# A change to a kernel

A Trainium2 kernel in raw Bass. Each change is traced through the code before it is run; then its result is given, and at the end why.

## The inputs

From the reference program:

~~~python
kernel_name = 'mk_adaln_d1_jaxref_r8_c929d4'
~~~

The reference program's inputs, by name, type and shape:

~~~text
L0_attn_x: float32 [16, 256, 128]
L0_attn_ln1_w: float32 [128]
L0_attn_Wq: float32 [128, 128]
L0_attn_Wk: float32 [128, 128]
L0_attn_Wv: float32 [128, 128]
L0_attn_rel_bias: float32 [32, 16]
L0_attn_scale: float32 [16]
L0_attn_Wo: float32 [128, 128]
L0_attn_ln2_w: float32 [128]
L0_attn_W1: float32 [128, 512]
L0_attn_W2: float32 [512, 128]
L0_ffn_gate_w: float32 [32, 128]
L0_ffn_w1: float32 [32, 128, 96]
L0_ffn_w3: float32 [32, 128, 96]
L0_ffn_w2: float32 [32, 96, 128]
L0_ffn_e_bias: float32 [32]
L0_c: float32 [16, 128]
L0_wmod: float32 [128, 768]
~~~

## The kernel

This version passes the check below. Parts that the changes do not touch are left out, as marked.

~~~python
from contextlib import ExitStack
import math
import numpy as np
import concourse.bass as bass
from concourse import mybir
ALU = mybir.AluOpType
ACT = mybir.ActivationFunctionType
F32 = mybir.dt.float32
BF16 = mybir.dt.bfloat16
I32 = mybir.dt.int32
U32 = mybir.dt.uint32
AX_X = mybir.AxisListType.X
RMAX = bass.bass_isa.ReduceOp.max
P = 128
NB, SEQ, D = 16, 256, 128
TPB = SEQ // P
NT = NB * TPB
# ... lines 18 to 20 left out
NE, TOPK, INNER = 32, 4, 96
# ... lines 22 to 26 left out
HW = SEQ + P
UW = 2 * HW
QH = 4
DW = 144
YROWS = NT * P * TOPK
PARTS = 2
FIRST_PART = 12
NV = PARTS * NE
REGION = max(FIRST_PART, NB - FIRST_PART) * SEQ + P
DUMMY = NV * REGION
XTILES = NT * TOPK + NV
XG = 4
# ... lines 39 to 46 stand in the diff
def bucket_one_hot():
# ... lines 48 to 57 left out
def build(nc, x, ln1_w, Wq, Wk, Wv, rel_bias, scale, Wo, ln2_w, W1, W2, gate_w, w1, w3, w2, e_bias, c, wmod,
          onehot, out):
    ctx = ExitStack()
    with ctx:
        def sb(name, shape, dt=F32):
            return ctx.enter_context(nc.sbuf_tensor(name, shape, dt))
        def sem(name):
            return ctx.enter_context(nc.semaphore(name))
        def dram(name, shape):
            return nc.dram_tensor(name, shape, F32, kind="Internal").ap()
        mod_rows = dram("mod_rows", (NB, 6 * D))
        dist_row = dram("dist_row", (H, RL))
# ... lines 70 to 75 stand in the diff
        rest = sb("rest", [P, P], BF16)
# ... lines 77 to 83 stand in the diff
        w2s = sb("w2s", [P, HID // P, D])
# ... lines 85 to 93 left out
        scT = sb("scT", [P, NB])
# ... lines 95 to 104 stand in the diff
        BIAS = sb("BIAS", [P, UNITS, UW])
# ... lines 106 to 110 left out
        var = sb("var", [P, NT])
        rstd = sb("rstd", [P, NT])
# ... lines 113 to 119 stand in the diff
        QKN = sb("QKN", [P, 2 * TPB * P])
# ... lines 121 to 125 left out
        QKT = YQ[:, NT * D:]
# ... lines 127 to 130 left out
        NARG = 2 * TPB * H + TPB
        arg = sb("arg", [P, NARG])
        rs = sb("rs", [P, NARG])
        nt1 = sb("nt1", [P, NARG])
# ... lines 135 to 141 stand in the diff
        yss = sb("yss", [P, NT])
        YN = sb("YN", [P, TPB, D])
        YNT = sb("YNT", [P, SEQ])
# ... lines 145 to 147 left out
        zt = XH
        hid_flat = [hid[i][:, :, :].rearrange("p c t -> p (c t)") for i in range(2)]
        mrow = hid_flat[1][0:NB, 0:6 * D].rearrange("b (m d) -> b m d", m=6)
# ... lines 151 to 159 stand in the diff
        score = sb("score", [P, TPB, NE])
        sel = sb("sel", [P, TPB, NE])
        top = sb("top", [P, TPB, 8])
        topi = sb("topi", [P, TPB, 8], U32)
        OH = [sb(f"OH{i}", [P, TPB, TOPK, NE], BF16) for i in range(2)]
        OHT = sb("OHT", [P, TPB, TOPK, NE])
# ... lines 166 to 196 stand in the diff
        xg = [PR[i][:, 0:XG * DW].rearrange("p (j w) -> p j w", w=DW) for i in range(4)]
# ... lines 198 to 203 left out
        G = [f[:, i * TPB * TOPK * D:(i + 1) * TPB * TOPK * D].rearrange("p (t k d) -> p t k d", t=TPB, k=TOPK)
# ... lines 205 to 209 left out
        PS = ctx.enter_context(nc.psum_tensor("PS", [P, 8, 512], F32))
        names = """ld_c ld_wm ident_ready ld_x0 ld_x ld_w ld_v ld_b ld_e pool_c pool_s pool_n
# ... lines 212 to 216 left out
            qkt_act qkt_dve qk_done l_ready g_max g_in g_dve exp_done pv_done yt_ready o2_done o3_done o4_done
# ... lines 218 to 227 stand in the diff
            return isinstance(b, int) and b in batches
        def bank(b, n=512, m=0):
            return PS[:, b, m:m + n]
        def pair_of(b, n):
# ... lines 232 to 244 stand in the diff
            eng.sem_inc(s["settled"], 1)
        class Steps:
            def __init__(self, eng, name, start=0, alone=False):
                self.eng, self.sem, self.n, self.at, self.alone = eng, s[name], start, 0, alone
# ... lines 249 to 252 left out
            def wait(self):
                self.eng.wait_ge(self.sem, self.at + self.n)
                if self.alone:
                    settle(self.eng)
# ... lines 257 to 273 left out
        def mean_var(dve, step, r, mean=mean, var=var, tmp=rstd, st1=st1, st2=st2):
# ... lines 275 to 283 left out
        def load_many(engine, table, at, top, n=8):
# ... lines 285 to 296 left out
        def _(sp):
# ... lines 298 to 343 left out
            sp.wait_ge(s["zero_ready"], 1)
# ... lines 345 to 353 stand in the diff
            sp.dma_start(w13v[:, :, 1, :], w3.rearrange("e d i -> d e i")).then_inc(s["ld_e"], 16)
            sp.wait_ge(s["zero_done"], 32)
            sp.wait_ge(s["pad_ready"], 1)
            def zero_behind(first):
                for row in load_many(mybir.EngineType.SP, pads, first, DUMMY):
# ... lines 359 to 365 stand in the diff
            def load_pair(rows, buf):
                for j in range(2 * XG):
# ... lines 368 to 375 stand in the diff
            def load_four(i):
                for pair in range(2):
                    rows = rows_at(i + 2 * pair + 4)
# ... lines 379 to 394 stand in the diff
            for b in range(NB):
                r = b % len(G)
                if b in (0, FIRST_PART):
                    slots = (FIRST_PART if b == 0 else NB) * TPB * TOPK
                    for g in range(SLOTS // 16):
                        sp.wait_ge(s[f"yst{g}"], 16 * 16 * (slots // SLOTS + (1 if g < slots % SLOTS // 16 else 0)))
                if b >= len(G):
                    sp.wait_ge(s[f"g_free{r}"], 1)
                sp.dma_start(G[r].rearrange("p t k d -> p (t k d)"), ysv[b]).then_inc(s[f"g_rows{r}"], 16)
        @block.gpsimd
        def _(pool):
# ... lines 406 to 417 left out
            pool.affine_select(out=rest[:, :], in_=rest[:, :], compare_op=ALU.is_ge, fill=0.0, base=0,
                               pattern=[[-1, P]], channel_multiplier=1)
            pool.memset(onesb[:, :], 1.0)
# ... lines 421 to 430 stand in the diff
            pool.memset(yidx[:, :].bitcast(F32), 0.0)
# ... lines 432 to 435 left out
            pool.memset(pad_row[:, :], 0.0).then_inc(s["zero_ready"], 1)
# ... lines 437 to 443 left out
            def scale_h(b, par):
                pool.wait_ge(s["xh_ready"], b + 1)
                settle(pool)
                pool.tensor_tensor(HB[par][:, :, :], XH[:, :, :], moda[:, bass.ds(b, 1), 1, :].to_broadcast([P, TPB, D]),
                                   ALU.mult).then_inc(s["h_scaled"], 1)
            def shift_h(b, par):
                pool.wait_ge(s["h_scaled"], b + 1)
                settle(pool)
                pool.tensor_tensor(HB[par][:, :, :], HB[par][:, :, :],
                                   moda[:, bass.ds(b, 1), 0, :].to_broadcast([P, TPB, D]), ALU.add).then_inc(s["h_ready"], 1)
# ... lines 454 to 571 left out
# ... lines 572 to 579 stand in the diff
                    for t in range(TPB):
                        for k in range(TOPK):
                            pool.indirect_dma_start(
# ... lines 583 to 596 stand in the diff
                            n = (half * groups + q) * YGROUP + j
# ... lines 598 to 606 stand in the diff
# ... lines 607 to 621 left out
            def raw(b, par):
                act.wait_ge(s["qkv_done"], b + 1)
                act.activation(RAW[par][:, :, :], PS[:, PRE:PRE + TPB, 0:3 * D], ACT.Copy).then_inc(s["raw_done"], 1)
# ... lines 625 to 694 left out
            def m_evac(b, n):
                act.wait_ge(s["m_t"], b + 1)
                act.activation(mT[n % 2], bank(0, SEQ), ACT.Copy).then_inc(s["m_tev"], 1)
# ... lines 698 to 708 left out
            def modulated(b, n, at_=4):
# ... lines 710 to 732 stand in the diff
                        for b, n in products:
                            y_squares(b, dust[n % 2])
                    elif not places:
                        for row in rows:
                            normal(*row, k)
                    relu(*batch)
                if places or not products:
                    for batch in rows:
                        normal(*batch, k)
# ... lines 742 to 763 stand in the diff
# ... lines 764 to 770 left out
            def a_T(i, par):
                act.wait_ge(s["at_pe"], i + 1)
                act.wait_ge(s["y_pe"], i + 1)
                act.activation(aT[par][0:INNER, :], PS[0:INNER, 2 + 2 * par, :], ACT.Copy).then_inc(s["at_act"], 1)
            act.sem_inc(s["at_act"], 2)
            def rows_ev(i, par):
                act.wait_ge(s["xt_pe"], i + 1)
                act.activation(xgT[par], bank(par), ACT.Copy).then_inc(s["xg_ev"], 1)
            def clear(n):
                if n < SLOTS // XG * LIVES:
# ... lines 781 to 787 stand in the diff
                    act.activation(yidx[:, m:m + XG].bitcast(F32), zero[:, :].to_broadcast([P, XG]), ACT.Copy
# ... lines 789 to 791 left out
            def step(i):
                if i + 1 < XSTEPS:
                    silu(i + 1, (i + 1) % 2)
                if i + 2 < XSTEPS:
                    rows_ev(i + 2, i % 2)
                a_T(i, i % 2)
                clear(i + 2)
# ... lines 799 to 807 left out
            for b in range(NB):
                act.wait_ge(s["acc_ready"], b + 1)
# ... lines 810 to 813 left out
        def _(pe):
# ... lines 815 to 861 left out
            def pair(b, par, j):
                if j == 0:
                    pe.wait_ge(s["qkt_act"], b + 1)
                if j == 2:
                    pe.wait_ge(s["qkt_dve"], b + 1)
                pe.wait_ge(s["l_ready"], b * UNITS + 2 * j + 2)
                for quad in range(QH):
                    r = slice(quad * QH * HD, (quad + 1) * QH * HD)
                    pe.matmul(bank(S_A + quad, SEQ), KT[par][r, 0:P], QM[par][r, j, :], start=True, stop=True)
                for quad in range(QH):
                    r = slice(quad * QH * HD, (quad + 1) * QH * HD)
                    last = pe.matmul(bank(S_A + quad, P, SEQ), KT[par][r, P:SEQ], QM[par][r, j, P:SEQ],
                                     start=True, stop=True)
                    if quad == 1:
                        last.then_inc(s["qk_done"], 1)
                last.then_inc(s["qk_done"], 1)
            def products(b, par, g, h_done=None):
# ... lines 879 to 1008 left out
            def ranks(b, n):
# ... lines 1010 to 1015 left out
# ... lines 1016 to 1022 stand in the diff
                    ranks(*places[0])
                if products:
                    hidden(*products[0])
                    m_transposes(*products[1])
                    mlp_out(*products[0])
                if products:
                    hidden(*products[1])
                    mlp_out(*products[1])
                for i, (b, n) in enumerate(rows):
                    row_transposes(b, n, b - 1, ROW_BANKS[i])
                if places:
                    ranks(*places[1])
                for i, batch in enumerate(rows):
                    scores(*batch, ROW_BANKS[i])
# ... lines 1037 to 1058 left out
            ranks(1, 1)
# ... lines 1060 to 1076 stand in the diff
            def rows_T(i, buf, turn):
                pe.wait_ge(s[f"x_rows{buf}"], 16 * XG * (turn + 1))
# ... lines 1079 to 1096 left out
            def down(i, par, experts):
                pe.wait_ge(s["at_act"], i + 1 + 2)
                pe.wait_ge(s["y_ev"], i * XG + XG)
# ... lines 1100 to 1107 left out
            def eight_steps(i, turn, now=None, ahead=None, left=XSTEPS):
                first = now is not None
                if first:
                    behind = []
                else:
                    ahead = experts(i + 1, 1)
                    behind = experts(i - 1, 1)
                    now = experts(i, 1)
                for n in range(8):
                    m, par = i + n, n % 2
                    if left >= n + 1:
                        gate_up(m + 1, 1 - par, ahead)
                    if left >= n + 2:
                        rows_T(m + 2, (n + 2) % 4, turn + (n + 2) // 4)
                    a_T(m, par)
                    if not first or n > 0:
                        down(m - 1, 1 - par, behind)
                    behind, now = now, ahead
                    if left >= n + 2 and n < 7:
                        ahead = experts(m + 2, 1)
            begin, ahead = experts(0, 1), experts(1, 1)
            rows_T(0, 0, 0)
# ... lines 1130 to 1136 stand in the diff
            pe.wait_ge(s["xg_ev"], XSTEPS)
            pe.wait_ge(s["y_ev"], XG * (XSTEPS + 2))
            n = 0
            for b in range(NB):
                if summed_on_pe(b):
                    r = b % len(G)
                    pe.wait_ge(s[f"g_rows{r}"], 16 * (b // len(G) + 1))
                    if n >= 4:
                        pe.wait_ge(s["acc_s"], n - 4 + 1)
                    for k in range(TOPK):
                        last = pe.matmul(bank(n % 4, SEQ), ident[:, :], G[r][:, :, k, :], start=(k == 0), stop=(k == TOPK - 1))
                    last.then_inc(s["ks_pe"], 1)
                    if b + len(G) < NB:
                        pe.wait_ge(s["ks_pe"], n + 1)
                        pe.sem_inc(s[f"g_free{r}"], 1)
                    n += 1
        @block.vector
        def _(dve):
            st = Steps(dve, "dve_s")
# ... lines 1156 to 1208 left out
            def plus_bias(b, u):
                dve.wait_ge(s["qk_done"], b * UNITS + u + 1)
                dve.wait_ge(s["exp_done"], b * UNITS + u + 1)
                at = S_A if u % 2 == 0 else S_B
# ... lines 1213 to 1358 left out
                sequence(b + 1, 0)
# ... lines 1360 to 1367 stand in the diff
                step = Steps(dve, "m_s")
                step.at = b * STEPS_M
                dve.wait_ge(s["m_z"], b + 1)
                for t in range(TPB):
                    c_ = b * TPB + t
                    root = rstd[:, c_:c_ + 1] if b < GROUP else rstd_g[:, 2 * TPB + j * TPB + t:2 * TPB + j * TPB + t + 1]
                    last = dve.scalar_tensor_tensor(zt[:, t, :], bank(3 + 4 * (n % 2), P, t * P), root,
# ... lines 1375 to 1381 stand in the diff
                step.wait()
# ... lines 1383 to 1386 left out
            def group_stats(g, first, n, nxt=()):
# ... lines 1388 to 1393 left out
                if nxt:
                    c_ = nxt[0][0] * TPB
                    dve.wait_ge(s["ys_ready"], nxt[1][0] + 1)
# ... lines 1397 to 1404 left out
            ids = nt1[:, 0:TPB * TOPK]
            oht = OHT[:, :, :, :].rearrange("p t k e -> p (t k) e")
            def pick(b, j):
# ... lines 1408 to 1436 left out
                step(dve.tensor_reduce(wsum[:, :], rk[:, :].rearrange("p (t k) -> p t k", t=TPB), AX_X, ALU.add))
# ... lines 1438 to 1444 stand in the diff
            def place(b, j):
# ... lines 1446 to 1448 left out
                step(dve.tensor_tensor(OHT[:, :, :, :], OH[j % 2][:, :, :, :],
                                       bank(6, TPB * NE, part_of(b) * TPB * NE).rearrange("p (t e) -> p t e", t=TPB).unsqueeze(2)
                                       .to_broadcast([P, TPB, TOPK, NE]), ALU.mult))
# ... lines 1452 to 1464 stand in the diff
                        place(*places[0])
                    if rows:
                        mlp_out(*rows[i], i)
                if rows:
                    group_stats(k, 0, 2 * TPB, pairs[k] if k < NPAIR else ())
# ... lines 1470 to 1475 stand in the diff
            pick(0, 0)
# ... lines 1477 to 1482 left out
            mlp_out(3, 3, 1)
# ... lines 1484 to 1547 stand in the diff
                if not first:
                    dve.wait_ge(s["y_ev"], i * XG - XG)
# ... lines 1550 to 1557 left out
            def y_evac(i, par, buf):
# ... lines 1559 to 1561 left out
                for k in range(XG):
                    dve.wait_ge(s["y_ev"], i * XG + (2 * XG + k))
# ... lines 1564 to 1566 left out
                    at_ = yidx[:, bass.ds(slots[k], 1)]
                    dve.tensor_tensor(at_, at_, tag[buf][:, k, 1:2], ALU.add).then_inc(s["y_ev"], 1)
            def step(i, n, left=XSTEPS):
                if left >= 1:
                    act_mul(i + 1, (n + 1) % 2)
                if left >= 2:
                    rows_ev(i + 2, (n + 2) % 4, first=at(i, 0, 1))
                if not at(i, 0):
                    y_evac(i - 1, (n + 1) % 2, (n + 3) % 4)
            for i in range(2):
                rows_ev(i, i, first=True)
# ... lines 1578 to 1584 stand in the diff
                i = XSTEPS - 4 + n
# ... lines 1586 to 1588 left out
            for b in range(NB):
                r, o = b % len(G), acc[b % 4]
# ... lines 1591 to 1597 stand in the diff
                    g = G[r]
                    dve.wait_ge(s[f"g_rows{r}"], 16 * (b // len(G) + 1))
                    dve.tensor_tensor(g[:, :, 0:2, :], g[:, :, 0:2, :], g[:, :, 2:4, :], ALU.add).then_inc(s["sum_s"], 1)
                    dve.wait_ge(s["sum_s"], 3 * m + 1)
                    dve.tensor_tensor(o, g[:, :, 0, :], g[:, :, 1, :], ALU.add).then_inc(s["sum_s"], 1)
# ... lines 1603 to 1609 stand in the diff
# ... lines 1610 to 1629 left out
~~~

## The check

Each version is built for the chip and then run in the instruction-level simulator with its race detector on. The run must end, and the outputs must be finite and agree with the reference within bounds. A version can fail by a data race, a semaphore race, a deadlock, NaN or inf, wrong values, a read of memory that it has not written, or a refusal by the build. The simulator fills memory that was never written with NaN and refuses most reads of bytes that still belong to an earlier tile. The race detector takes semaphore waits and drains, with what follows from them, as order. Queue order serves between TensorE's matmuls and transposes, except in the row-tile case below; on another engine it does not order a compute instruction's write after an earlier compute instruction's read, whatever the distance. It also counts as data races, when nothing orders them, two engines on one PSUM bank and 32-partition quadrant, reads included; two matmuls from different row tiles of one tiling mode into one bank and quadrant; and two Pool instructions in which different Q7 cores both read or both write the same 16 partitions, the cores being counted from each operand's start partition. A wait on an engine's compute instruction covers its earlier compute instructions. Most reads of SBUF or PSUM bytes last written under another tensor's name are refused, padding included.

## Change 1, to the kernel above

~~~diff
--- before.py
+++ after.py
@@ -39,8 +39,11 @@
 SLOTS = 64
 LIVES = YROWS // (SLOTS * P)
 YGROUP = 4
+PGROUPS = FIRST_PART * TPB * TOPK // YGROUP
 XSTEPS = XTILES // XG
 GROUP = 4
+BUFS = 8
+PTILES = [FIRST_PART * TPB * TOPK + NE, (NB - FIRST_PART) * TPB * TOPK + NE]
 NPAIR = NB // 2
 S_A, S_B = 0, 2
 PRE, CTX = 4, 6
@@ -70,6 +73,7 @@
         dist_rep = dram("dist_rep", (H, P, RL))
         xs = dram("xs", (DUMMY + P, DW))
         ys = dram("ys", (YROWS, D))
+        table = nc.dram_tensor("table", (PARTS, 4, P), I32, kind="Internal").ap()
         ident = sb("ident", [P, P])
         identb = sb("identb", [P, P], BF16)
         tri = sb("tri", [P, P], BF16)
@@ -77,7 +81,7 @@
         onesb = sb("onesb", [P, P], BF16)
         ones = sb("ones", [P, 1])
         iota_v = sb("iota_v", [P, NV])
-        tile_no = sb("tile_no", [P, 2])
+        tile_no = sb("tile_no", [P, 1])
         wqkv = sb("wqkv", [P, 3 * D])
         wo = sb("wo", [P, D])
         w1s = sb("w1s", [P, HID])
@@ -95,10 +99,11 @@
         relb = sb("relb", [NBUCKET, H])
         flagf = sb("flagf", [P, 4])
         flagi = sb("flagi", [1, 4], I32)
-        modb = sb("modb", [P, NB, 4, D])
-        mod_flat = modb[:, :, :, :].rearrange("p b m d -> p (b m d)")
-        moda = mod_flat[:, 0:NB * 2 * D].rearrange("p (b m d) -> p b m d", b=NB, m=2)
-        wm = mod_flat[:, NB * 2 * D:NB * 2 * D + 6 * D]
+        modb = sb("modb", [P, NB * 4 * D])
+        gates = [modb[:, i * NB * D:(i + 1) * NB * D].rearrange("p (b d) -> p b d", b=NB) for i in range(2)]
+        moda_flat = modb[:, 2 * NB * D:]
+        moda = moda_flat.rearrange("p (b m d) -> p b m d", b=NB, m=2)
+        wm = modb[:, 0:6 * D]
         X = sb("X", [P, NT, D])
         YQ = sb("YQ", [P, NT * D + GROUP * TPB * TOPK * DW])
         Y = YQ[:, 0:NT * D].rearrange("p (n d) -> p n d", d=D)
@@ -113,7 +118,8 @@
         st1 = sb("st1", [P, NT])
         st2 = sb("st2", [P, NT])
         XH = sb("XH", [P, TPB, D])
-        hT = [sb(f"hT{i}", [P, SEQ]) for i in range(2)]
+        early = sb("early", [P, 2 * SEQ + UW])
+        hT = [early[:, i * SEQ:(i + 1) * SEQ] for i in range(2)]
         HB = [sb(f"HB{i}", [P, TPB, D]) for i in range(2)]
         ssq = [sb(f"ssq{i}", [P, TPB]) for i in range(2)]
         hsq = sb("hsq", [P, TPB, D])
@@ -135,7 +141,7 @@
         nt2 = sb("nt2", [P, NARG])
         em = sb("em", [P, TPB])
         L = [sb(f"L{i}", [P, UW]) for i in range(2)]
-        LM = sb("LM", [P, UW])
+        LM = early[:, 2 * SEQ:]
         PR = [sb(f"PR{i}", [P, UW]) for i in range(4)]
         YT = sb("YT", [P, H // 4, SEQ])
         rden = sb("rden", [P, TPB, H])
@@ -151,9 +157,10 @@
         mtmp = hid_flat[1][0:NB, 6 * D:8 * D].rearrange("b (m d) -> b m d", m=2)
         oneh = hid_flat[0][0:NBUCKET, 0:RL]
         drow = hid_flat[0][0:H, RL:2 * RL]
-        h2_flat = [QKT[:, i * TPB * TOPK * DW:(i + 1) * TPB * TOPK * DW] for i in range(GROUP)]
+        ROWN = TPB * TOPK * DW
+        h2_flat = [f[:, i * ROWN:(i + 1) * ROWN] for f, n in ((QKT, 4), (moda_flat, 3), (early, 1)) for i in range(n)]
         ROWS = [f.rearrange("p (t k w) -> p t k w", t=TPB, k=TOPK) for f in h2_flat]
-        H2T = [PR[i][:, SEQ:2 * SEQ] for i in range(2)]
+        H2T = [YNT[:, :], YN[:, :, :].rearrange("p t d -> p (t d)")]
         XN = [QKN[:, i * SEQ:(i + 1) * SEQ].rearrange("p (t d) -> p t d", t=TPB) for i in range(2)]
         modT = sb("modT", [P, 2, NB])
         th = [sb(f"th{i}", [P, TPB, NE]) for i in range(2)]
@@ -166,31 +173,32 @@
         rank = sb("rank", [P, TPB, NE])
         rk = sb("rk", [P, TPB * TOPK])
         wsum = sb("wsum", [P, TPB])
-        posi = [sb(f"posi{i}", [P, TPB * TOPK], I32) for i in range(GROUP)]
+        posi = [sb(f"posi{i}", [P, TPB * TOPK], I32) for i in range(BUFS)]
         mean_g = sb("mean_g", [P, GROUP * TPB])
         rstd_g = sb("rstd_g", [P, GROUP * TPB])
         nmr_g = sb("nmr_g", [P, GROUP * TPB])
         var_g = sb("var_g", [P, GROUP * TPB])
         tg = [sb(f"tg{i}", [P, GROUP * TPB]) for i in range(3)]
         place_no = sb("place_no", [P, NT * TOPK])
-        group_no = sb("group_no", [P, 2])
-        cnt = sb("cnt", [P, NV])
+        group_no = sb("group_no", [P, 2 * PARTS])
+        cnt = sb("cnt", [P, NE])
         pads = sb("pads", [1, NV], I32)
-        over = sb("over", [P, 2])
-        ends = sb("ends", [P, NV])
-        endi = sb("endi", [P, 2, NV], I32)
-        edge = sb("edge", [P, 2, NV])
-        part = sb("part", [P, NV])
-        upto = sb("upto", [P, NV])
-        lead = sb("lead", [P, NV])
-        tend = sb("tend", [P, NV])
-        onesf = sb("onesf", [P, NV])
-        ge = sb("ge", [P, 2, NV])
-        gl = sb("gl", [P, 2, NV])
-        gp = sb("gp", [P, 2, NV])
-        gt = sb("gt", [P, NV])
-        late = sb("late", [P, 2])
-        tv = sb("tv", [P, 7])
+        over = sb("over", [P, 1])
+        ends = sb("ends", [P, NE])
+        endi = sb("endi", [P, 2, NE], I32)
+        edge = sb("edge", [P, 2, NE])
+        part = sb("part", [P, NE])
+        upto = sb("upto", [P, NE])
+        lead = sb("lead", [P, NE])
+        tend = sb("tend", [P, NE])
+        onesf = sb("onesf", [P, NE])
+        ge = sb("ge", [P, NE])
+        gl = sb("gl", [P, NE])
+        gp = sb("gp", [P, NE])
+        gt = sb("gt", [P, NE])
+        tsum = sb("tsum", [P, 4])
+        tpos = sb("tpos", [P, 2])
+        tv = sb("tv", [P, PARTS, 4], I32)
         treg = sb("treg", [1, 7, P], I32)
         pad_row = sb("pad_row", [P, DW])
         zero = sb("zero", [P, 1])
@@ -218,10 +226,10 @@
             ynt_ready o5_done y_ready
             c_s m_t m_tev m_hid relu_act w1_scaled m_z z_done
             m_s rt_s rg_s r_t r_tev r_lg r_bk r_th r_mask r_rank ln_ready xn_ready  pos_ready
-             cnt_pe zero_ready zero_done  x_rows0 x_rows1 x_rows2 x_rows3  tv_pe tv_ready t_ready tw_pe tw_ready
+             cnt_pe zero_ready zero_done  x_rows0 x_rows1 x_rows2 x_rows3  t_ready wr_t ld_t
             xt_pe xt_ev gu_pe sg_act a_dve at_pe at_act y_pe y_ev xg_ev yz yst0 yst1 yst2 yst3 pad_ready pad_done settled
-             acc_s sum_s acc_ready ost0 ost1 ost2 ost3 ks_pe scat0 scat1 scat2 scat3 h2_copies""".split()
-        names += [f"g_rows{i}" for i in range(len(G))] + [f"g_free{i}" for i in range(len(G))]
+             acc_s sum_s acc_ready ost0 ost1 ost2 ost3 ks_pe scat0 scat1 scat2 scat3 scat4 scat5 scat6 scat7 h2_copies""".split()
+        names += [f"g_rows{i}" for i in range(len(G))] + [f"g_free{i}" for i in range(NB - len(G))]
         s = {n: sem(n) for n in names}
         block = ctx.enter_context(nc.Block())
         def at(b, *batches):
@@ -232,13 +240,15 @@
             return [(b, n), (b + 1, n + 1)]
         ROW_BANKS = (0, 4)
         pairs = [pair_of(2 * k, 2 * (k % 2)) for k in range(NPAIR)]
+        def scattered(n, batches=NB):
+            return 16 * TPB * TOPK * len([b for b in range(batches) if b % BUFS == n])
         def part_of(b):
             return 0 if b < FIRST_PART else 1
         def all_turns(eng, turn, entered=False):
             def pair(k):
                 return pairs[k] if 0 <= k < NPAIR else []
             def one(k):
-                turn(pair(k), pair(k - 1), pair(k - 2) if k > 2 else [], pair(k + 1), k, (k - 1) // 2)
+                turn(pair(k), pair(k - 1), pair(k - 2) if k > 2 else [], pair(k + 1), k)
             for k in range(3 if entered else 2, NPAIR + 2):
                 one(k)
         def settle(eng):
@@ -345,9 +355,10 @@
             sp.dma_start(bass.AP(xs.tensor, (REGION - P) * DW, [[DW, P], [REGION * DW, NV], [1, DW]]),
                          pad_row[:, :].unsqueeze(1).to_broadcast([P, NV, DW])).then_inc(s["zero_done"], 16)
             sp.dma_start(xs[DUMMY:DUMMY + P, :], pad_row[:, :]).then_inc(s["zero_done"], 16)
-            sp.wait_ge(s["h_ready"], NB)
-            sp.dma_start(modb[:, :, :, :].rearrange("p b m d -> p b (m d)"),
-                         bass.AP(mod_rows.tensor, 2 * D, [[0, P], [6 * D, NB], [1, 4 * D]])).then_inc(s["ld_mod"], 16)
+            sp.wait_ge(s["md_pe"], 1)
+            for i in range(2):
+                sp.dma_start(gates[i], bass.AP(mod_rows.tensor, (2 + 3 * i) * D, [[0, P], [6 * D, NB], [1, D]])
+                             ).then_inc(s["ld_mod"], 16)
             sp.wait_ge(s["l_ready"], NB * UNITS + 2)
             w13v = w13.rearrange("p (e g i) -> p e g i", e=NE, g=2)
             sp.dma_start(w13v[:, :, 0, :], w1.rearrange("e d i -> d e i")).then_inc(s["ld_e"], 16)
@@ -359,7 +370,19 @@
                     sp.dma_start(xs[bass.ds(row, P), :], pad_row[:, :]).then_inc(s["pad_done"], 16)
             for first in range(0, NE, 8):
                 zero_behind(first)
-            sp.wait_ge(s["t_ready"], 1)
+            def table_out(part):
+                sp.wait_ge(s["t_ready"], part + 1)
+                sp.dma_start(table[part].rearrange("j p -> p j"), tv[:, part, :], allow_slow_non_contiguous=True).then_inc(s["wr_t"], 16)
+            def table_in(part):
+                sp.wait_ge(s["wr_t"], 16 * (part + 1))
+                n = 3 if part else 4
+                sp.dma_start(treg[0:1, part:part + 2 * n - 1:2, :], table[part:part + 1, 0:n, :]).then_inc(s["ld_t"], 16)
+                if part:
+                    g = slice(PGROUPS, SLOTS * LIVES // YGROUP)
+                    sp.dma_start(treg[0:1, 6, g], table[part:part + 1, 3, g]).then_inc(s["ld_t"], 16)
+            table_out(0)
+            table_in(0)
+            sp.wait_ge(s["ld_t"], 16)
             rows_of = treg[0:1, 2:4, :].rearrange("p a b -> p (a b)")
             def rows_at(i):
                 return load_many(mybir.EngineType.SP, rows_of, i * XG, DUMMY)
@@ -368,8 +391,8 @@
                     sp.dma_start(xg[buf + j // XG][:, j % XG, :],
                                  xs[bass.ds(rows[j], P), :]).then_inc(s[f"x_rows{buf + j // XG}"], 16)
             first, second = rows_at(0), rows_at(2)
-            for i in range(GROUP):
-                sp.wait_ge(s[f"scat{i}"], 16 * TPB * TOPK * FIRST_PART // GROUP)
+            for i in range(BUFS):
+                sp.wait_ge(s[f"scat{i}"], scattered(i, FIRST_PART))
             sp.wait_ge(s["pad_done"], 16 * NE)
             load_pair(first, 0)
             load_pair(second, 2)
@@ -379,16 +402,20 @@
                     sp.wait_ge(s["xt_ev"], i + 2 * pair + 2 + 2)
                     load_pair(rows, 2 * pair)
             sp.wait_ge(s["pad_ready"], 2)
-            early = FIRST_PART * TPB * TOPK // (4 * XG) - 1
-            for i in range(early):
-                for first in range(NE, NV, 8):
-                    if (first - NE) // 8 == i or i == 0 and (first - NE) // 8 >= early:
-                        zero_behind(first)
+            early_fours = PTILES[0] // (4 * XG) - 1
+            for i in range(early_fours):
+                if NE + 8 * i < NV:
+                    zero_behind(NE + 8 * i)
                 load_four(4 * i)
-            for i in range(GROUP):
-                sp.wait_ge(s[f"scat{i}"], 16 * NT * TOPK // GROUP)
+                if i == early_fours - 3:
+                    table_out(1)
+                if i == early_fours - 2:
+                    table_in(1)
+            for i in range(BUFS):
+                sp.wait_ge(s[f"scat{i}"], scattered(i))
             sp.wait_ge(s["pad_done"], 16 * NV)
-            with sp.Fori(early, XSTEPS // 4 - 1) as four:
+            sp.wait_ge(s["ld_t"], 48)
+            with sp.Fori(early_fours, XSTEPS // 4 - 1) as four:
                 load_four(four * 4)
             sp.wait_ge(s["y_ev"], XG * (XSTEPS + 2))
             ysv = ys[0:YROWS, :].rearrange("(b p t k) d -> b p (t k d)", b=NB, t=TPB, p=P)
@@ -421,10 +448,11 @@
             pool.memset(ones[:, :], 1.0)
             pool.memset(onesf[:, :], 1.0)
             pool.iota(iota_v[:, :], [[1, NV]], base=0, channel_multiplier=0, allow_small_or_imprecise_dtypes=True)
-            pool.iota(tile_no[:, :], [[P, 2]], base=0, channel_multiplier=1, allow_small_or_imprecise_dtypes=True)
+            pool.iota(tile_no[:, :], [[0, 1]], base=0, channel_multiplier=1, allow_small_or_imprecise_dtypes=True)
             pool.iota(place_no[:, :], [[P * TPB * TOPK, NB], [1, TPB * TOPK]], base=0, channel_multiplier=TPB * TOPK,
                       allow_small_or_imprecise_dtypes=True)
-            for j, first in enumerate((YGROUP - 1, YGROUP + 2 * XG)):
+            for j, first in enumerate((YGROUP - 1, YGROUP + 2 * XG, YGROUP - 1 - YGROUP * PGROUPS,
+                                       YGROUP + 2 * XG + PTILES[0] - YGROUP * PGROUPS)):
                 pool.iota(group_no[:, j:j + 1], [[0, 1]], base=first, channel_multiplier=YGROUP,
                           allow_small_or_imprecise_dtypes=True)
             pool.memset(zero[:, :], 0.0)
@@ -572,8 +600,8 @@
             for left in range(4, -1, -1):
                 sequence(NB - 1 - left, left % 2 ^ 1, left)
             def scatter(g):
-                for j in range(GROUP):
-                    b = g * GROUP + j
+                for j in range(BUFS):
+                    b = g * BUFS + j
                     pool.wait_ge(s["pos_ready"], b + 1)
                     pool.wait_ge(s["h2_copies"], b + 1)
                     settle(pool)
@@ -583,14 +611,16 @@
                                 out=xs, out_offset=bass.IndirectOffsetOnAxis(
                                     ap=posi[j][:, t * TOPK + k:t * TOPK + k + 1], axis=0),
                                 in_=ROWS[j][:, t, k, :], in_offset=None).then_inc(s[f"scat{j}"], 16)
-            with pool.Fori(0, NB // GROUP) as g:
+            with pool.Fori(0, NB // BUFS) as g:
                 scatter(g)
             def y_rows(life):
                 for half in range(2):
                     groups = SLOTS // YGROUP // 2
                     for q in range(groups):
                         m = life * (2 * groups) + half * groups + q
-                        ends_at = pool.value_load(passes_of[:, bass.ds(m, 1)], min_val=1, max_val=XG * (XSTEPS + 2))
+                        if m == PGROUPS:
+                            pool.wait_ge(s["ld_t"], 48)
+                        ends_at = pool.value_load(passes_of[:, m:m + 1], min_val=1, max_val=XG * (XSTEPS + 2))
                         pool.wait_ge(s["y_ev"], ends_at)
                         settle(pool)
                         for j in range(YGROUP):
@@ -598,9 +628,9 @@
                             pool.indirect_dma_start(
                                 out=ys, out_offset=bass.IndirectOffsetOnAxis(ap=yidx[:, n:n + 1], axis=0),
                                 in_=YQ[:, n * D:(n + 1) * D], in_offset=None).then_inc(s[f"yst{n // 16}"], 16)
-            pool.wait_ge(s["tw_ready"], 1)
+            pool.wait_ge(s["ld_t"], 16)
             passes_of = treg[0:1, 6, :]
-            with pool.Fori(0, LIVES) as life:
+            for life in range(LIVES):
                 y_rows(life)
         @block.scalar
         def _(act):
@@ -710,23 +740,23 @@
                 act.wait_ge(s["r_t"], b + 1)
                 act.activation(H2T[n % 2], bank(at_, SEQ), ACT.Identity, bias=modT[:, 0, b:b + 1], scale=modT[:, 1, b:b + 1]
                                ).then_inc(s["r_tev"], 1)
-            def scored(b, n, used):
+            def scored(b, n):
                 act.wait_ge(s["r_lg"], b + 1)
-                if not at(b, 0, 1, 2, 3):
-                    act.wait_ge(s[f"scat{n}"], used * (16 * TPB * TOPK))
+                if b >= BUFS:
+                    act.wait_ge(s[f"scat{b % BUFS}"], scattered(b % BUFS, b))
                 act.activation(th[n % 2][:, :, :].rearrange("p t e -> p (t e)"), bank(5, TPB * NE),
                                ACT.Tanh, scale=0.5).then_inc(s["r_th"], 1)
-            def routed(b, n, used):
+            def routed(b, n):
                 modulated(b, n)
-                scored(b, n, used)
+                scored(b, n)
             def copies(b, n, at_=4):
                 act.wait_ge(s["r_bk"], b + 1)
-                act.activation(ROWS[n][:, :, :, 0:D], bank(at_, SEQ).rearrange("p (t d) -> p t d", t=TPB).unsqueeze(2)
+                act.activation(ROWS[b % BUFS][:, :, :, 0:D], bank(at_, SEQ).rearrange("p (t d) -> p t d", t=TPB).unsqueeze(2)
                                .to_broadcast([P, TPB, TOPK, D]), ACT.Copy)
-                act.activation(ROWS[n][:, :, :, D + 1], place_no[:, bass.ds(b * TPB * TOPK, TPB * TOPK)]
+                act.activation(ROWS[b % BUFS][:, :, :, D + 1], place_no[:, bass.ds(b * TPB * TOPK, TPB * TOPK)]
                                .rearrange("p (t k) -> p t k", t=TPB), ACT.Copy).then_inc(s["h2_copies"], 1)
             dust = [m[:, :, :].rearrange("p t d -> p (t d)") for m in (hsq, HB[0])]
-            def turn(products, rows, places, nxt, k, used):
+            def turn(products, rows, places, nxt, k):
                 for i, batch in enumerate(products):
                     m_evac(*batch)
                     if i == 0:
@@ -742,22 +772,23 @@
                 for i, batch in enumerate(rows):
                     modulated(*batch, ROW_BANKS[i])
                 for i, batch in enumerate(rows):
-                    scored(*batch, used)
+                    scored(*batch)
                     copies(*batch, ROW_BANKS[i])
             m_evac(0, 0)
             context(NB - 1, 1)
             relu(0, 0)
             yn_T(NB - 1)
+            act.activation(LM, zero[:, :].to_broadcast([P, UW]), ACT.Copy)
             m_evac(1, 1)
             normal(0, 0, 0)
             relu(1, 1)
-            routed(0, 0, 0)
+            routed(0, 0)
             copies(0, 0)
             m_evac(2, 2)
             relu(2, 2)
             m_evac(3, 3)
             normal(1, 1, 1)
-            routed(1, 1, 0)
+            routed(1, 1)
             relu(3, 3)
             copies(1, 1)
             all_turns(act, turn)
@@ -781,7 +812,7 @@
                     m = n * XG % SLOTS
                     if n == NT // XG:
                         for j in range(GROUP):
-                            act.wait_ge(s[f"scat{j}"], 16 * NT * TOPK // GROUP)
+                            act.wait_ge(s[f"scat{j}"], scattered(j))
                     if n >= SLOTS // XG and m % 16 == 0:
                         act.wait_ge(s[f"yst{m // 16}"], 16 * 16)
                     act.activation(YQ[:, m * D:(m + XG) * D], zero[:, :].to_broadcast([P, XG * D]), ACT.Copy)
@@ -1016,7 +1047,7 @@
                 count(2 * half, tri, OH[n % 2][:, 0, :, :], start=at(b, 0))
                 count(2 * half + 1, onesb, OH[n % 2][:, 0, :, :])
                 count(2 * half + 1, tri, OH[n % 2][:, 1, :, :]).then_inc(s["r_rank"], 1)
-            def turn(products, rows, places, nxt, k, used):
+            def turn(products, rows, places, nxt, k):
                 if products:
                     m_transposes(*products[0])
                 if places:
@@ -1060,17 +1091,8 @@
             all_turns(pe, turn)
             pe.wait_ge(s["pos_ready"], NB)
             all_before(NB - 1, PARTS - 1).then_inc(s["cnt_pe"], 1)
-            pe.wait_ge(s["tv_ready"], 1)
             pe.wait_ge(s["h2_copies"], NB)
-            for j in range(4):
-                last = pe.matmul(PS[0:1, 1, j * P:(j + 1) * P], tv[:, j:j + 1], ident[:, :], start=True, stop=True)
-            last.then_inc(s["tv_pe"], 1)
-            pe.wait_ge(s["tv_ready"], 2)
-            for j in range(3):
-                last = pe.matmul(PS[0:1, 0, j * P:(j + 1) * P], tv[:, 4 + j:5 + j], ident[:, :], start=True, stop=True)
-            last.then_inc(s["tw_pe"], 1)
-            pe.wait_ge(s["t_ready"], 1)
-            pe.wait_ge(s["tw_ready"], 1)
+            pe.wait_ge(s["ld_t"], 16)
             pe.wait_ge(s["ld_e"], 32)
             e_of = treg[0:1, 0:2, :].rearrange("p a b -> p (a b)")
             w2f = w2e[:, :, :].rearrange("i e d -> i (e d)")
@@ -1130,7 +1152,10 @@
             rows_T(1, 1, 0)
             gate_up(0, 0, begin)
             eight_steps(0, 0, begin, ahead)
-            with pe.Fori(1, XSTEPS // 8 - 1) as eight:
+            with pe.Fori(1, PTILES[0] // (8 * XG) - 1) as eight:
+                eight_steps(eight * 8, eight * 2)
+            pe.wait_ge(s["ld_t"], 48)
+            with pe.Fori(PTILES[0] // (8 * XG) - 1, XSTEPS // 8 - 1) as eight:
                 eight_steps(eight * 8, eight * 2)
             eight_steps(XSTEPS - 8, XSTEPS // 4 - 2, left=7)
             down(XSTEPS - 1, 1, experts(XSTEPS - 1, 1))
@@ -1360,8 +1385,8 @@
             for left in range(4, -1, -1):
                 sequence(NB - 1 - left, left % 2 ^ 1, left=left)
             normalize(NB - 1)
-            dve.wait_ge(s["ld_mod"], 16)
-            dve.wait_ge(s["h_scaled"], NB)
+            dve.wait_ge(s["ld_mod"], 32)
+            dve.wait_ge(s["h_ready"], NB)
             dve.wait_ge(s["yr_ready"], 1)
             STEPS_M, STEPS_R, STEPS_G = 4, 11, 15
             def mlp_out(b, n, j):
@@ -1375,7 +1400,7 @@
                                                     tok1(Y, b, t), ALU.mult, ALU.add)
                 last.then_inc(s["z_done"], 1)
                 dve.wait_ge(s["z_done"], b + 1 + 1)
-                step(dve.tensor_tensor(zt[:, :, :], zt[:, :, :], modb[:, bass.ds(b, 1), 0, :].to_broadcast([P, TPB, D]),
+                step(dve.tensor_tensor(zt[:, :, :], zt[:, :, :], gates[0][:, bass.ds(b, 1), :].to_broadcast([P, TPB, D]),
                                        ALU.mult))
                 step.wait()
                 step(dve.tensor_tensor(tok(X, b, 0, TPB), tok(X, b, 0, TPB), zt[:, :, :], ALU.add))
@@ -1438,7 +1463,7 @@
                 step.wait()
                 step(dve.reciprocal(wsum[:, :], wsum[:, :]))
                 step.wait()
-                dve.tensor_tensor(ROWS[j][:, :, :, D],
+                dve.tensor_tensor(ROWS[b % BUFS][:, :, :, D],
                                   rk[:, :].rearrange("p (t k) -> p t k", t=TPB),
                                   wsum[:, :].unsqueeze(2).to_broadcast([P, TPB, TOPK]), ALU.mult)
                 assert step.n == STEPS_R - 2, step.n
@@ -1452,13 +1477,64 @@
                 step.wait()
                 step(dve.tensor_reduce(rk[:, :], oht, AX_X, ALU.add))
                 step.wait()
-                dve.scalar_tensor_tensor(posi[j][:, :], ids, float(REGION), rk[:, :], ALU.mult, ALU.add
+                dve.scalar_tensor_tensor(posi[b % BUFS][:, :], ids, float(REGION), rk[:, :], ALU.mult, ALU.add
                                          ).then_inc(s["pos_ready"], 1)
                 assert step.n == STEPS_R, step.n
                 if b == FIRST_PART:
                     dve.scalar_tensor_tensor(pads[:, 0:NE], iota_v[0:1, 0:NE], float(REGION), PS[0:1, 6, 0:NE],
                                              ALU.mult, ALU.add).then_inc(s["pad_ready"], 1)
-            def turn(products, rows, places, nxt, k, used):
+            def counted(p):
+                st(dve.tensor_copy(cnt[:, :], bank(6, NE, p * TPB * NE)))
+            def table_ends():
+                st.wait()
+                st(dve.tensor_tensor_scan(ends[:, :], onesf[:, :], cnt[:, :], 0.0, ALU.mult, ALU.add))
+                st.wait()
+                for j in range(2):
+                    last = dve.tensor_scalar(endi[:, j, :], ends[:, :], float(j * (P - 1)), None, ALU.add)
+                st(last)
+                st.wait()
+                st(dve.tensor_scalar(endi[:, :, :], endi[:, :, :], 7, None, ALU.logical_shift_right))
+                st.wait()
+                st(dve.tensor_copy(edge[:, :, :], endi[:, :, :]))
+                st.wait()
+                st(dve.tensor_tensor(part[:, :], edge[:, 1, :], edge[:, 0, :], ALU.subtract))
+                st.wait()
+                st(dve.tensor_tensor_scan(upto[:, :], onesf[:, :], part[:, :], 0.0, ALU.mult, ALU.add))
+                st(dve.scalar_tensor_tensor(lead[:, :], part[:, :], float(-P), cnt[:, :], ALU.mult, ALU.subtract))
+                st.wait()
+                st(dve.tensor_tensor(tend[:, :], edge[:, 0, :], upto[:, :], ALU.add))
+                st(dve.tensor_scalar(lead[:, :], lead[:, :], float(REGION), None, ALU.add))
+            def table_rows(p):
+                st.wait()
+                st(dve.tensor_scalar(ge[:, :], tend[:, :], tile_no[:, 0:1], None, ALU.is_le))
+                st(dve.tensor_scalar(gt[:, :], edge[:, 0, :], group_no[:, 2 * p:2 * p + 1], None, ALU.is_le))
+                st.wait()
+                st(dve.tensor_reduce(tsum[:, 0:1], ge[:, :], AX_X, ALU.add))
+                st(dve.tensor_tensor(gl[:, :], ge[:, :], lead[:, :], ALU.mult))
+                st(dve.tensor_tensor(gp[:, :], ge[:, :], part[:, :], ALU.mult))
+                st(dve.tensor_tensor(gt[:, :], gt[:, :], part[:, :], ALU.mult))
+                st.wait()
+                st(dve.tensor_reduce(tsum[:, 1:2], gl[:, :], AX_X, ALU.add))
+                st(dve.tensor_reduce(tsum[:, 2:3], gp[:, :], AX_X, ALU.add))
+                st(dve.tensor_reduce(tsum[:, 3:4], gt[:, :], AX_X, ALU.add))
+                st(dve.tensor_scalar(over[:, :], tsum[:, 0:1], float(NE), None, ALU.is_ge))
+                dve.tensor_scalar(tv[:, p, 0:1], tsum[:, 0:1], float(NE - 1), None, ALU.min)
+                st.wait()
+                st(dve.scalar_tensor_tensor(tpos[:, 0:1], tile_no[:, :], float(P), tsum[:, 1:2], ALU.mult, ALU.add))
+                st(dve.tensor_tensor(tpos[:, 1:2], tile_no[:, :], tsum[:, 2:3], ALU.subtract))
+                dve.scalar_tensor_tensor(tv[:, p, 3:4], tsum[:, 3:4], 1.0, group_no[:, 2 * p + 1:2 * p + 2], ALU.mult, ALU.add)
+                st.wait()
+                st(dve.scalar_tensor_tensor(tpos[:, 0:1], over[:, :], float(DUMMY), tpos[:, 0:1], ALU.mult, ALU.add))
+                st(dve.scalar_tensor_tensor(tpos[:, 1:2], over[:, :], float(YROWS // P), tpos[:, 1:2], ALU.mult, ALU.add))
+                st.wait()
+                dve.tensor_scalar(tv[:, p, 1:2], tpos[:, 0:1], float(p * NE * REGION), float(DUMMY), ALU.add, ALU.min)
+                st(dve.tensor_scalar(tpos[:, 1:2], tpos[:, 1:2], float(p * YGROUP * PGROUPS), float(YROWS // P), ALU.add,
+                                     ALU.min))
+                st.wait()
+                st(dve.tensor_scalar(over[:, :], tpos[:, 1:2], float(SLOTS), float(-SLOTS), ALU.is_ge, ALU.mult))
+                st.wait()
+                dve.tensor_tensor(tv[:, p, 2:3], tpos[:, 1:2], over[:, :], ALU.add).then_inc(s["t_ready"], 1)
+            def turn(products, rows, places, nxt, k):
                 for i in range(2):
                     if places and i == 0:
                         pick(*places[0])
@@ -1470,6 +1546,10 @@
                 if places:
                     pick(*places[1])
                     place(*places[1])
+                    if places[0][0] == FIRST_PART:
+                        counted(0)
+                        table_ends()
+                        table_rows(0)
             mlp_out(0, 0, 0)
             group_stats(0, 0, TPB)
             y_rows(NB - 1)
@@ -1484,64 +1564,11 @@
             group_stats(2, 0, 2 * TPB, pairs[2])
             all_turns(dve, turn, entered=True)
             dve.wait_ge(s["cnt_pe"], 1)
-            st(dve.tensor_copy(cnt[:, :].rearrange("p (h e) -> p h e", h=PARTS),
-                               bank(6, PARTS * TPB * NE).rearrange("p (h t e) -> p h t e", h=PARTS, t=TPB)[:, :, 0, :]))
-            st.wait()
-            dve.scalar_tensor_tensor(pads[:, NE:], iota_v[0:1, NE:], float(REGION), cnt[0:1, NE:], ALU.mult, ALU.add
+            counted(1)
+            st.wait()
+            dve.scalar_tensor_tensor(pads[:, NE:], iota_v[0:1, NE:], float(REGION), cnt[0:1, :], ALU.mult, ALU.add
                                      ).then_inc(s["pad_ready"], 1)
-            st(dve.tensor_tensor_scan(ends[:, :], onesf[:, :], cnt[:, :], 0.0, ALU.mult, ALU.add))
-            st.wait()
-            for j in range(2):
-                last = dve.tensor_scalar(endi[:, j, :], ends[:, :], float(j * (P - 1)), None, ALU.add)
-            st(last)
-            st.wait()
-            st(dve.tensor_scalar(endi[:, :, :], endi[:, :, :], 7, None, ALU.logical_shift_right))
-            st.wait()
-            st(dve.tensor_copy(edge[:, :, :], endi[:, :, :]))
-            st.wait()
-            st(dve.tensor_tensor(part[:, :], edge[:, 1, :], edge[:, 0, :], ALU.subtract))
-            st.wait()
-            st(dve.tensor_tensor_scan(upto[:, :], onesf[:, :], part[:, :], 0.0, ALU.mult, ALU.add))
-            st(dve.scalar_tensor_tensor(lead[:, :], part[:, :], float(-P), cnt[:, :], ALU.mult, ALU.subtract))
-            st.wait()
-            st(dve.tensor_tensor(tend[:, :], edge[:, 0, :], upto[:, :], ALU.add))
-            st(dve.tensor_scalar(lead[:, :], lead[:, :], float(REGION), None, ALU.add))
-            st.wait()
-            for j in range(2):
-                last = dve.tensor_scalar(ge[:, j, :], tend[:, :], tile_no[:, j:j + 1], None, ALU.is_le)
-            st(last)
-            st.wait()
-            st(dve.tensor_tensor(gl[:, :, :], ge[:, :, :], lead[:, :].unsqueeze(1).to_broadcast([P, 2, NV]), ALU.mult))
-            st(dve.tensor_reduce(tv[:, 0:2], ge[:, :, :], AX_X, ALU.add))
-            st.wait()
-            st(dve.tensor_reduce(nt2[:, 0:2], gl[:, :, :], AX_X, ALU.add))
-            st(dve.tensor_scalar(tv[:, 0:2], tv[:, 0:2], float(NV - 1), None, ALU.min))
-            st.wait()
-            st(dve.scalar_tensor_tensor(nt1[:, 0:2], tile_no[:, :], float(P), nt2[:, 0:2], ALU.mult, ALU.add))
-            st(dve.tensor_scalar(over[:, :], tv[:, 0:2], float(NE), float(-NE), ALU.is_ge, ALU.mult))
-            st.wait()
-            dve.tensor_tensor(tv[:, 0:2], tv[:, 0:2], over[:, :], ALU.add)
-            dve.tensor_scalar(tv[:, 2:4], nt1[:, 0:2], float(DUMMY), None, ALU.min).then_inc(s["tv_ready"], 1)
-            st(dve.tensor_tensor(gp[:, :, :], ge[:, :, :], part[:, :].unsqueeze(1).to_broadcast([P, 2, NV]), ALU.mult))
-            st(dve.tensor_scalar(gt[:, :], edge[:, 0, :], group_no[:, 0:1], None, ALU.is_le))
-            st.wait()
-            st(dve.tensor_reduce(rk[:, 0:2], gp[:, :, :], AX_X, ALU.add))
-            st(dve.tensor_tensor(gt[:, :], gt[:, :], part[:, :], ALU.mult))
-            st.wait()
-            st(dve.tensor_tensor(wsum[:, :], tile_no[:, :], rk[:, 0:2], ALU.subtract))
-            st(dve.tensor_reduce(rk[:, 2:3], gt[:, :], AX_X, ALU.add))
-            st.wait()
-            st(dve.tensor_scalar(wsum[:, :], wsum[:, :], float(YROWS // P), None, ALU.min))
-            st(dve.tensor_tensor(tv[:, 6:7], rk[:, 2:3], group_no[:, 1:2], ALU.add))
-            st.wait()
-            st(dve.tensor_scalar(late[:, :], wsum[:, :], float(SLOTS), float(-SLOTS), ALU.is_ge, ALU.mult))
-            dve.wait_ge(s["tv_pe"], 1)
-            dve.tensor_copy(treg[:, 0:4, :].rearrange("p a b -> p (a b)"), PS[0:1, 1, :]).then_inc(s["t_ready"], 1)
-            st.wait()
-            dve.tensor_tensor(tv[:, 4:6], wsum[:, :], late[:, :], ALU.add).then_inc(s["tv_ready"], 1)
-            dve.wait_ge(s["tw_pe"], 1)
-            dve.tensor_copy(treg[:, 4:7, :].rearrange("p a b -> p (a b)"), PS[0:1, 0, 0:3 * P]).then_inc(s["tw_ready"], 1)
-            dve.wait_ge(s["tw_ready"], 1)
+            dve.wait_ge(s["ld_t"], 16)
             slots_of = treg[0:1, 4:6, :].rearrange("p a b -> p (a b)")
             def rows_ev(i, buf, first=False):
                 dve.wait_ge(s["xt_pe"], i + 1)
@@ -1578,7 +1605,15 @@
             act_mul(0, 0)
             for i in range(4):
                 step(i, i)
-            with dve.Fori(1, XSTEPS // 4 - 1) as four:
+                if i == 1:
+                    table_ends()
+                if i == 2:
+                    table_rows(1)
+            with dve.Fori(1, PTILES[0] // (4 * XG)) as four:
+                for n in range(4):
+                    step(four * 4 + n, n)
+            dve.wait_ge(s["ld_t"], 48)
+            with dve.Fori(PTILES[0] // (4 * XG), XSTEPS // 4 - 1) as four:
                 for n in range(4):
                     step(four * 4 + n, n)
             for n in range(4):
@@ -1591,7 +1626,7 @@
                 if summed_on_pe(b):
                     dve.wait_ge(s["ks_pe"], n + 1)
                     dve.tensor_tensor(o, bank(n % 4, SEQ).rearrange("p (t d) -> p t d", t=TPB),
-                                      modb[:, b:b + 1, 3, :].to_broadcast([P, TPB, D]), ALU.mult).then_inc(s["acc_s"], 1)
+                                      gates[1][:, b:b + 1, :].to_broadcast([P, TPB, D]), ALU.mult).then_inc(s["acc_s"], 1)
                     n += 1
                     dve.wait_ge(s["acc_s"], n)
                 else:
@@ -1603,7 +1638,7 @@
                     dve.wait_ge(s["sum_s"], 3 * m + 2)
                     if b + len(G) < NB:
                         dve.sem_inc(s[f"g_free{r}"], 1)
-                    dve.tensor_tensor(o, o, modb[:, b:b + 1, 3, :].to_broadcast([P, TPB, D]), ALU.mult).then_inc(s["sum_s"], 1)
+                    dve.tensor_tensor(o, o, gates[1][:, b:b + 1, :].to_broadcast([P, TPB, D]), ALU.mult).then_inc(s["sum_s"], 1)
                     m += 1
                     dve.wait_ge(s["sum_s"], 3 * m)
                 dve.tensor_tensor(tok(X, b, 0, TPB), tok(X, b, 0, TPB), o, ALU.add).then_inc(s["acc_ready"], 1)
~~~

### Trace

1. Hunks in order.
   - Constants: PGROUPS = 12·2·4/4 = 24, BUFS = 8, PTILES = [96+32, 32+32] = [128, 64].
   - New DRAM `table` (2,4,128) int32. `tile_no` becomes one column.
   - `modb` becomes flat: gates in 0:4096, `moda` in 4096:8192, `wm` in 0:768.
   - `early` (512+768 = 1280 columns) holds hT and LM.
   - ROWS gets eight buffers: QKT 4, `moda_flat` 3, `early` 1. H2T moves to YNT and YN.
   - Table temporaries shrink to NE; `tv` is int32. `posi` and `scat` become eight.
   - SP: earlier gate load, table out and back through DRAM, new early loop.
   - Pool: iotas, scatter over eight buffers, `life` unrolled. ACT: waits by `scattered`, LM cleared.
   - PE: the `tv` transposes are gone. DVE: part 0's table is built inside the turns, part 1's between expert steps.

2. Shapes. ROWN = 2·4·144 = 1152. QKT is 4608 wide and holds four. `moda_flat` is 4096 and needs 3456. `early` is 1280 and needs 1152. Space does not grow: hT and LM merely merge, and the four extra `posi` cost 128 bytes per partition against larger savings in `ge`, `gl`, `gp`.

3. Are all 144 columns of a row written before the scatter reads them? Columns 0:129 and 129 are written by `copies` and `pick`; 130:144 are stale. In the moda region the modulation DMA wrote them. In `early`, 0:512 is hT, and 512:1280 is written by `act.activation(LM, zero...)`. All bytes carry the names `modb` and `early`, so the name rule holds. The clear follows `context(NB - 1, 1)`; the exact users of LM are left out.

4. Can ROWS[4..6] overwrite live moda? Its readers are `scale_h` and `shift_h` on Pool. DVE has `dve.wait_ge(s["h_ready"], NB)` before the MLP phase, and ACT's copies(4) follow DVE's statistics through PE. `h_ready` is the later of the two Pool increments, so both reads are covered.

5. Gate load. `wm` lies under gates[0], so the DMA must follow PE's read of wm: `sp.wait_ge(s["md_pe"], 1)`. That `mod_rows` is already in DRAM rests on left-out SP lines. Offsets (2+3i)·D give chunks 2 and 5, the old indices 0 and 3 from 2·D. Two DMAs make 32, and DVE waits for 32.

6. Buffer reuse. For b=8, `scattered(0, 8)` = 128, that is batch 0 alone. For b=12 on scat4 it is 128, batch 4. SP's part 0 waits are 256 for scat0..3 and 128 for scat4..7. Could batch 12 help meet the 128? Its scatter needs `h2_copies` 13, and ACT reaches that only after scat4 ≥ 128. `clear(8)` waits 256 on scat0..3, the buffers that lie in YQ.

7. H2T. PR now receives expert rows while batches 12..15 are still routed; xg takes PR[0:576], which covered the old H2T. YNT and YN are last read by PE for batch 15. ACT's write waits `r_t`, and a wait covers PE's earlier instructions; the place of batch 15's projection on PE is left out.

8. Does `counted(0)` collide in bank 6? It runs in turn k=8 after place(13), whose `pos_ready` has already fired. PE's next bank 6 work is ranks(14), whose matmuls read OH from pick(14). DVE issues pick(14) after `counted(0)`, and a wait on it covers the read. The order inside ranks is left out, but `pads` at b=12 reads bank 6 in the same position before ranks(13). The columns 0:32 are the ones `pads` treats as part 0's total.

9. `counted(1)` reads bank 6 after `cnt_pe`, yet PE no longer waits for part 1's table before its first expert steps. PE's first down needs at_act ≥ 3, hence a_T(0) on ACT, hence PE's a_T(0), hence DVE's act_mul(0), issued after `counted(1)`. Banks 0 and 1 for rows_T follow `h2_copies` NB. The destination banks of gate_up and down are left out; ACT reads banks 2 and 4 for aT.

10. Table arithmetic, part 0. 12·256·4 = 12288 rows = 96 tiles, at most 31 partial ends, so at most 127 of 128 tiles. Over tiles: tpos0 ≥ 0, plus 204800, min DUMMY. Slot: 128, minus 64, gives 64, columns 8192:8320 of YQ's 8704. Part 1: position +32·3200 = 102400, slot +96, at most 63 of 64 tiles. Group m=24: group_no = 3, base 12+128−96+96 = 140 = 128+4+8, matching the eight preset `y_ev`. Group 31: 168+31 = 199, under the `value_load` maximum 200.

11. DVE hazards. In `table_rows` each read of tsum, tpos, over or ge has an `st.wait()` after its writer, and `over` is rewritten only after waits cover its readers. The `t_ready` increment is on the last tv write and follows the others. Round two begins with `counted(1)` and `st.wait()`. The fp32 to int32 outputs stay below 2^24.

12. DMA of the table. `treg` rows 0:7:2 take four rows; rows 1:6:2 take three; row 6 takes 24:32. ld_t goes 16, then 48. SP waits 16 itself before the later ones, so no foreign increment meets that wait. wr_t 16 and 32 are likewise serial.

13. Deadlock? early_fours = 7. i=4: load_four(16), then table_out(1), with t_ready 2 from DVE step 2. i=5: load_four(20) needs rows_T(23), done by PE at m=21. Then table_in(1). PE waits 48 before eight=3, m=24; its m=23 needs x rows of step 25, loaded by load_four(20). No cycle. i=6 loads steps 28..31, tiles 112..127. The Fori from 7 to 10 loads 32..47, after ld_t 48. DVE's four=1..7 ends at step 31 with slots up to 123.

14. Clears and pads. clear(28), at step 26, needs y 48..63, finished by tile 94, step 23, so Pool can scatter them without part 1's table. `zero_behind` runs for 32, 40, 48, 56: all 32, and pad_done reaches 16·64. g_free: r = b − len(G) is below NB − len(G), and where len(G) is under 8 the list only grows.

15. Weighing. No printed line gives a fault. The riskiest access is DVE's bank 6 read in `counted(0)` after `pos_ready` has fired; PE's need of pick(14)'s OH closes it. What remains is the LM clear, YNT reuse and `md_pe`, whose partners are left out. The forecast is that the version passes.

Verdict before the run: it passes the check (chance of passing: 77 in 100).

### Result

The version passed the check. It also gave the right result on a Trainium2 chip.

## Why change 1 passed

A near version failed with a data race:

~~~text
RaceCondition: Single-core race (core 0)
READ(cnt) without proper synchronization with prior op WRITE(cnt) which is DVE instruction #930, but this READ is only synchronized with DVE instructions through #929.
Prior Instruction I-12092 : DVE TensorCopy wait:S[cnt_pe]>=1 out=[dt.float32@cnt_set:[[32, 128], [1, 32]]] in=[dt.float32@PS_set+3136:[[4096, 128], [1, 32]]]  update:S[dve_s]++1
[cut]
~~~

From that version to this one:

~~~diff
--- before.py
+++ after.py
@@ -1566,4 +1566,5 @@
             dve.wait_ge(s["cnt_pe"], 1)
             counted(1)
+            st.wait()
             dve.scalar_tensor_tensor(pads[:, NE:], iota_v[0:1, NE:], float(REGION), cnt[0:1, :], ALU.mult, ALU.add
                                      ).then_inc(s["pad_ready"], 1)
~~~

The easiest place to break is `cnt`. Before the change, `pads[:, NE:]` read `cnt` after an `st.wait()` that followed the copy. The change moves the copy into `counted(p)`, which counts its increment but does not wait. For part 0 nothing else is needed: `table_ends()` opens with `st.wait()`, and part 0's `pads` reads PSUM.

For part 1 the `pads` instruction reads `cnt[0:1, :]` before `table_ends()` is ever called, so the `st.wait()` between `counted(1)` and `pads` is the only order.

The near version lacks exactly that line. Its message names the TensorCopy #930, which waits on `cnt_pe`, writes `cnt` and reads `PS_set+3136`. That is 6·512 + 64, bank 6 of part 1. It says the READ is synchronized only through #929. The reader is cut from the message, but in the printed code it can only be the `pads` instruction that follows: the next reader of `cnt` stands in `table_ends()`, behind its `st.wait()`.

The rule comes from the message, and the Trainium skill's Vector engine page agrees: queue order and the DRAIN do not make a same-engine read after write safe. A stale `cnt` could misplace the padding rows on a chip; that is not run. The remaining table steps put `st.wait()` between each write and its dependent read.

The trace in hindsight. The forecast was right. Step 11 decided it: it names "`counted(1)` and `st.wait()`", the pair on which the near version fails, though step 15 ranks the bank 6 read of `counted(0)` as riskier. Step 7 is false where it says "while batches 12..15 are still routed". SP loads expert rows only after `ld_t` reaches 16, hence after `t_ready` 1, which DVE gives after `place(13)`; by then 12 and 13 have their scores, so only 14 and 15 can overlap. Its conclusion stands. Steps 3, 5, 7, 8 and 9 rested partly on left-out lines: the users of `LM`, the writes of `mod_rows`, the last projection, the order inside `ranks`, the banks of `gate_up`. The pass settles these doubts for the checker on the paths that ran, and the chip run gave the right result.

To carry over. When a copy is moved into a helper that increments but does not wait, check every instruction after each call that reads its output on the same Vector queue, above all one standing before the next helper that opens with a wait.
